# A change to a kernel

A Trainium2 kernel in Tile. Each change is traced through the code before it is run; then its result is given, and at the end why.

## The inputs

From the reference program:

~~~python
kernel_name = 'mk_cond_seq_d4_seqx_r4_11be6b'
~~~

The reference program's inputs, by name, type and shape:

~~~text
x: float32 [16, 256, 288]
cond_1152: float32 [16, 288]
L0_cond_P: float32 [288, 64]
L0_cond_W: float32 [2016, 288]
L0_cond_b: float32 [2016]
L1_cond_W_qkv: float32 [288, 864]
L1_cond_b_qkv: float32 [864]
L1_cond_W_proj: float32 [288, 288]
L1_cond_b_proj: float32 [288]
L1_cond_W_fc1: float32 [288, 1152]
L1_cond_b_fc1: float32 [1152]
L1_cond_W_fc2: float32 [1152, 288]
L1_cond_b_fc2: float32 [288]
L1_cond_W_ada: float32 [288, 1728]
L1_cond_b_ada: float32 [1728]
L2_cond_qkv_w: float32 [288, 864]
L2_cond_qkv_b: float32 [864]
L2_cond_out_w: float32 [288, 288]
L2_cond_out_b: float32 [288]
L2_cond_w1: float32 [288, 1152]
L2_cond_b1: float32 [1152]
L2_cond_w2: float32 [1152, 288]
L2_cond_b2: float32 [288]
L2_cond_ada_w: float32 [288, 1728]
L2_cond_ada_b: float32 [1728]
L3_cond_w_qkv: float32 [288, 864]
L3_cond_b_qkv: float32 [864]
L3_cond_w_proj: float32 [288, 288]
L3_cond_b_proj: float32 [288]
L3_cond_w_fc1: float32 [288, 1152]
L3_cond_b_fc1: float32 [1152]
L3_cond_w_fc2: float32 [1152, 288]
L3_cond_b_fc2: float32 [288]
L3_cond_w_ada: float32 [288, 1728]
L3_cond_b_ada: float32 [1728]
~~~

## The kernel

This version passes the check below. Parts that the changes do not touch are left out, as marked.

~~~python
# ... lines 1 to 3 stand in the diff
from concourse import mybir
from concourse.masks import make_identity
F32 = mybir.dt.float32
F32R = mybir.dt.float32r
BF16 = mybir.dt.bfloat16
F16 = mybir.dt.float16
AF = mybir.ActivationFunctionType
ALU = mybir.AluOpType
AX = mybir.AxisListType
PSUM = bass.MemoryType.PSUM
DRAM = bass.MemoryType.DRAM
C, T, H, HD, FF = 288, 256, 16, 18, 1152
P = 128
SM = 18 ** -0.5
NOSYNC = mybir.DependencyInfo(mybir.DependencyClass.NoSync, mybir.DependencyReason.DATA)
# ... lines 19 to 34 stand in the diff
        E = ctx.enter_context
        self.const = E(tc.tile_pool(name="const", bufs=1))
        self.wp = E(tc.tile_pool(name="wp", bufs=1))
        self.stp = E(tc.tile_pool(name="stp", bufs=2))
        self.xp = E(tc.tile_pool(name="xp", bufs=3))
        self.gp = E(tc.tile_pool(name="gp", bufs=2))
        self.xnp = E(tc.tile_pool(name="xnp", bufs=3))
        self.hp = E(tc.tile_pool(name="hp", bufs=3))
        self.qkp = E(tc.tile_pool(name="qkp", bufs=1))
        self.ep = E(tc.tile_pool(name="ep", bufs=4))
        self.glp = E(tc.tile_pool(name="glp", bufs=1))
# ... lines 46 to 53 stand in the diff
        nc, const = self.nc, self.const
        self.ident = const.tile([P, P], F32, name="ident")
        make_identity(nc, self.ident)
# ... lines 57 to 75 left out
        self.qs, self.ks, self.vv = [], [], []
        for i in range(4):
            q = const.tile([P, 4, T], F32R, name=f"qs{i}")
            k = const.tile([P, 4, T], F32R, name=f"ks{i}")
            v = const.tile([P, 2, H, 56], BF16, name=f"vv{i}") if i < self.NV else None
            self.qs.append(q)
            self.ks.append(k)
            if v is not None:
                self.vv.append(v)
        self.siT = const.tile([P, 3, 16], F32, name="siT")
        sh = [const.tile([P, 2, 5, 32], F32R, name=f"shT{i}") for i in range(2)]
        self.shT = [sh[i % 2] for i in range(self.NL)]
        self.scT = [const.tile([P, 2, 3, 16], F32, name=f"scT{i}") for i in range(self.NL)]
        self.xd = [self.dr.tile([self.NB * T, C], F32, name=f"xd{i}") for i in range(self.NL)]
        self.gd = [self.dr.tile([16, 2, C], F32, name=f"gd{i}") for i in range(self.NL)]
        self.qd = [self.dr.tile([2, 64, 16, T], F32, name=f"qd{i}") for i in range(2)]
    def ones(self):
        o = self.ep.tile([P, 2, T], F32, name="one1", tag="e32")
        i = self.nc.vector.memset(o, 1.0)
        if self.late:
            self.tc.add_manual_dep(i.ins, self.late, NOSYNC, reason="after what others wait for")
# ... lines 97 to 99 left out
        for v in self.vv:
            self.nc.vector.tensor_copy(v[:, :, :, 54:55], self.one.unsqueeze(2).unsqueeze(3).to_broadcast([P, 2, H, 1]))
    def silu(self, cond, Ws):
        self.Ws, nc = Ws, self.nc
        self.L = [dict() for _ in range(self.NL)]
        c = self.stage()[:16, 0:C]
        nc.sync.dma_start(c, cond)
# ... lines 107 to 113 stand in the diff
        nc.vector.tensor_copy(self.siT[0:32, 2, :], ps[0:32, 32:48])
        nc.vector.memset(self.siT[32:33, 2, :], 1.0)
    def stage(self):
        return self.stp.tile([P, 864], F32, name="st", tag="st")
    def split(self, hi, lo, src):
        self.nc.scalar.copy(hi, src)
        self.nc.vector.tensor_sub(lo, src, hi)
    def split_w(self, l, hi, lo, src):
        self.nc.scalar.copy(hi, src)
# ... lines 123 to 138 stand in the diff
        for j in range(6):
            h, a = divmod(j, 3)
            cs = slice(j * C, j * C + C)
            st = self.stage().rearrange("p (k c) -> p k c", k=3)
# ... lines 143 to 154 stand in the diff
                continue
# ... lines 156 to 162 stand in the diff
                nc.vector.tensor_scalar(self.scT[l][:, h, 0:2], v[:, 0:2], 1.0, None, ALU.add)
                for r in rep:
                    nc.vector.tensor_scalar(self.scT[l][r, h, 2], v[0:32, 2], 1.0, None, ALU.add)
                continue
            s4 = self.shT[l][:, h, 0:4].rearrange("p (k a) (d b) -> p k a d b", a=2, d=2)
            s5 = self.shT[l][:, h, 4].rearrange("p (d b) -> p d b", d=2)
            v2, v3 = v[:, 0:2].unsqueeze(2).to_broadcast([P, 2, 2, 16]), v[0:32, 2:3].to_broadcast([32, 2, 16])
            nc.vector.tensor_copy(s4[:, :, 0], v2)
            nc.vector.tensor_sub(s4[:, :, 1], v2, s4[:, :, 0])
            for r in rep:
                nc.vector.tensor_copy(s5[r], v3)
            nc.vector.scalar_tensor_tensor(s5[rep[2]], v3, 1.0, s5[rep[2]], ALU.mult, ALU.subtract)
    def prep_in(self, l, h, w, c0, n, W, b, perm=0):
        nc = self.nc
        cs = slice(c0, c0 + n)
        st = self.stage()[:, 0:3 * n].rearrange("p (k c) -> p k c", k=3)
        nc.sync.dma_start(st[:, 0:2], W[0:256, cs].rearrange("(k p) c -> p k c", p=128))
        for r in range(3):
            nc.sync.dma_start(st[r * 32:r * 32 + 32, 2], W[256:288, cs])
        nc.sync.dma_start(st[96:128, 2], b[cs].unsqueeze(0).to_broadcast([32, n]))
        if perm:
            st = st.rearrange("p k (r a d) -> p k d a r", a=2, d=HD)
            j = c0 // C
            parts = [(w[:, :, o:o + 16 * m].rearrange("p k (d a r) -> p k d a r", a=2, r=8), st[:, :, d:d + m], slice(o, o + 16 * m), slice(16 * d, 16 * d + 16 * m))
                     for o, d, m in ((256 * j, 0, 16), (512 + 32 * j, 16, 2))]
        else:
            parts = [(w[:, :, cs], st, cs, slice(0, n))]
        for wv, sv, _, _ in parts:
            for k in range(2):
# ... lines 192 to 211 stand in the diff
            yield from f(0)
    def weights(self, l, name, shape):
        w = self.L[l].get(name)
        if w is None:
            w = self.L[l][name] = self.L[l - 1][name] if l else self.wp.tile(shape, F32R, name=name, tag=name)
        return w
    def prep_q(self, l):
        wq = self.weights(l, "wq", [P, 5, 3 * C])
        for j in range(2):
            yield from self.prep_in(l, 0, wq, j * C, C, self.Ws[l]["qkv"], self.Ws[l]["b_qkv"], 1)
    def prep_v(self, l):
        wq = self.weights(l, "wq", [P, 5, 3 * C])
        yield from self.prep_in(l, 0, wq, 2 * C, C, self.Ws[l]["qkv"], self.Ws[l]["b_qkv"])
    def prep_o(self, l):
        nc, W = self.nc, self.Ws[l]
        wo = self.weights(l, "wo", [P, 5, C])
        st = self.stage()
        nc.sync.dma_start(st[:, 0:576].rearrange("p (k c) -> p k c", k=2), W["proj"][0:256].rearrange("(k p) c -> p k c", p=128))
        for r in range(3):
            nc.sync.dma_start(st[r * 32:r * 32 + 32, 576:864], W["proj"][256:288])
        nc.sync.dma_start(st[96:128, 576:864], W["b_proj"].unsqueeze(0).to_broadcast([32, C]))
        s3 = st.rearrange("p (k c) -> p k c", k=3)
        w4 = wo[:, 0:4, :].rearrange("p (k a) c -> p k a c", a=2)
        self.split_w(l, w4[:, :, 0], w4[:, :, 1], s3[:, 0:2])
# ... lines 236 to 242 stand in the diff
            yield from self.prep_in(l, 1, w1, 256 * j, 256 if j < 4 else 128, self.Ws[l]["fc1"], self.Ws[l]["b_fc1"])
    def prep_2(self, l):
        nc, W = self.nc, self.Ws[l]
        w2 = self.weights(l, "w2", [P, 2, 9, C])
        w2b = self.weights(l, "w2b", [P, C])
        for k in range(3):
            st = self.stage()
            s3 = st.rearrange("p (k c) -> p k c", k=3)
            nc.sync.dma_start(s3, W["fc2"][k * 384:k * 384 + 384].rearrange("(k p) c -> p k c", p=128))
            self.split_w(l, w2[:, 0, k * 3:k * 3 + 3], w2[:, 1, k * 3:k * 3 + 3], s3)
# ... lines 253 to 264 stand in the diff
                nc.tensor.transpose(p0v[:, k, t * 128:t * 128 + 128], src[:, t, k * 128:k * 128 + 128], self.ident)
        for t in range(2):
            nc.tensor.transpose(p1[:96, t * 128:t * 128 + 128], src[:, t, 256:352], self.ident)
        p1 = p1[:, 0:256]
        if scale is None:
            h4 = hT[:, 0:4].rearrange("p (k a) t -> p k a t", a=2)
            self.split(h4[:, :, 0], h4[:, :, 1], p0v)
            nc.scalar.copy(hT[0:96, 4], p1[0:96])
            nc.vector.scalar_tensor_tensor(hT[64:96, 4], p1[64:96], 1.0, hT[64:96, 4], ALU.mult, ALU.subtract)
        else:
            for k in range(2):
                s = scale[:, k, b:b + 1]
                nc.scalar.activation(hT[:, 2 * k], p0v[:, k], AF.Copy, scale=s)
                nc.vector.scalar_tensor_tensor(hT[:, 2 * k + 1], p0v[:, k], s, hT[:, 2 * k], ALU.mult, ALU.subtract)
            nc.scalar.activation(hT[0:96, 4], p1[0:96], AF.Copy, scale=scale[0:96, 2, b:b + 1])
            nc.vector.scalar_tensor_tensor(hT[64:96, 4], p1[64:96], scale[64:96, 2, b:b + 1], hT[64:96, 4], ALU.mult, ALU.subtract)
        nc.vector.tensor_copy(hT[96:128, 4], self.oh[96:128, b:b + 1].to_broadcast([32, T]))
    def layernorm(self, x):
# ... lines 283 to 292 left out
        xn = self.xnp.tile([P, 2, 352], F32, name="xn", tag="xn")
        nb = self.smp.tile([P, 2], F32, name="nb")
        nc.vector.scalar_tensor_tensor(nb, mv[:, :, 0], -1.0, rs, ALU.mult, ALU.mult)
        for t in range(2):
            nc.scalar.activation(xn[:, t, 0:288], x[:, t], AF.Identity, bias=nb[:, t:t + 1], scale=rs[:, t:t + 1])
        self.rep3(xn)
        return xn
    def rep3(self, xn):
        self.nc.vector.tensor_copy(xn[:, :, 288:352].rearrange("p t (r c) -> p t r c", r=2),
                                   xn[:, :, 256:288].unsqueeze(2).to_broadcast([P, 2, 2, 32]))
    def s1(self, g):
        nc, b, l = self.nc, g["b"], g["l"]
        x = g.get("xt")
        if x is None:
            x = self.xp.tile([P, 2, C], F32, name="x", tag="x", bufs=2)
            nc.sync.dma_start(x, self.xsrc(l)[b * T:b * T + T].rearrange("(t p) c -> p t c", p=128))
# ... lines 309 to 315 stand in the diff
        qk = [self.qkp.tile([P, 5, T], F32R, name=f"qk{i}", tag=f"qk{i}") for i in range(2)]
# ... lines 317 to 323 stand in the diff
                    nc.tensor.matmul(ps[:r, m * 256:m * 256 + 256], L["wq"][:, k, c0:c0 + r], hT[:, a], start=i == 0, stop=i == 6)
            psv = ps[:r, 0:mn * 256].rearrange("p (m t) -> p m t", m=mn)
            self.split(qk[0][:r, m0:m0 + mn], qk[1][:r, m0:m0 + mn], psv)
# ... lines 327 to 330 left out
    def store_rows(self, qd, hl, j, m0):
        v = qd[0:54].rearrange("(i d) x t -> i (d x) t", i=3)
        for i, src in enumerate(hl):
            at = ((slice(0, 3, 2), slice(1, 2)), (slice(0, 2), slice(2, 3)))[j][i]
            n = 2 - i
            if m0 < 4:
                dst = v[at, 0:256].rearrange("i (m p) t -> p i m t", p=128)
                src = src[:, m0:m0 + 2]
                for k in range(n):
                    self.nc.sync.dma_start(dst[:, k], src)
            else:
                for k in range(n):
                    self.nc.sync.dma_start(v[at, 256:288][k], src[32 * j:32 * j + 32, 4])
    def s1v(self, g):
# ... lines 345 to 351 stand in the diff
            r1 = self.tmp.tile([P, H, HD], F32, name="r1", tag="t1", bufs=4)
            nc.scalar.copy(vv[:, t, :, 0:18], pv)
            nc.vector.tensor_sub(r1, pv, vv[:, t, :, 0:18])
            nc.scalar.copy(vv[:, t, :, 18:36], r1)
            nc.gpsimd.tensor_sub(vv[:, t, :, 36:54], r1, vv[:, t, :, 18:36])
            yield
    def stacks(self, g, half):
        j = (g["i"] % 2) * 2 + half
        return self.qs[j], self.ks[j]
    def load_stacks(self, g):
        v = self.qd[g["i"] % 2].rearrange("j r (a hf p) t -> j a hf r (p t)", a=2, hf=2)
        for half in range(2):
            for par in range(2):
                for j, dst in enumerate(self.stacks(g, half)):
                    self.nc.sync.dma_start(dst.bitcast(F32)[64 * par:64 * par + 64].rearrange("r p t -> r (p t)"), v[j, par, half])
            yield
    def s2(self, g):
        nc = self.nc
        for p in range(8):
# ... lines 371 to 384 stand in the diff
                for par in range(2):
                    nc.sync.dma_start(qs.bitcast(F32)[64 * par + 54:64 * par + 55].rearrange("o p (q t) -> o (p q) t", q=2), nm[8 * par:8 * par + 8].bitcast(F32))
# ... lines 387 to 417 stand in the diff
                pf = po.rearrange("p q h c -> p (q h) c")
                nc.vector.tensor_reduce(s.rearrange("p q h d -> p (q h) d"), pf[:, :, 0:54].rearrange("p h (a d) -> p h d a", a=3), AX.X, ALU.add)
                nc.vector.reciprocal(rc, po[:, :, :, 54])
                ov = o[:, :, (p // 2) * 72:(p // 2) * 72 + 72].rearrange("p q (h d) -> p q h d", h=4)
                nc.gpsimd.tensor_mul(ov, s, rc.unsqueeze(3).to_broadcast([P, 2, 4, HD]))
            if p == 7:
                self.rep3(o)
# ... lines 425 to 431 stand in the diff
        nc.vector.tensor_mul(d, ps, gt)
        (nc.gpsimd if e in self.POOL_ADD else nc.vector).tensor_add(g["x"][:, t], g["x"][:, t], d)
    def gate(self, g, h):
        gt = self.gp.tile([P, C], F32, name="gt", tag="gt")
        self.nc.sync.dma_start(gt, self.gd[g["l"]][g["b"], h].unsqueeze(0).to_broadcast([P, C]))
        return gt
    def s4(self, g):
        b = g["b"]
        x = g["x"] = self.xp.tile([P, 2, C], F32, name="xr", tag="xr", bufs=2)
# ... lines 441 to 447 stand in the diff
            yield
    def s5a(self, g):
        L = self.L[g["l"]]
# ... lines 451 to 464 stand in the diff
                    nc.tensor.matmul(ps[:, m * 256:m * 256 + 256], L["w1"][:, k, c0:c0 + 128], hT[:, a], start=i == 0, stop=i == 6)
            psv = ps[:, 0:mn * 256].rearrange("p (m t) -> p m t", m=mn)
# ... lines 467 to 471 left out
    def s6(self, g):
        nc, b = self.nc, g["b"]
        gh, gl, L = g["gh"], g["gl"], self.L[g["l"]]
        gt = self.gate(g, 1)
        for t in range(2):
            s = slice(t * 128, t * 128 + 128)
            mm = [(self.ohr[96:128, b:b + 1].to_broadcast([32, 128]), L["w2b"][96:128])]
            for k in range(9):
                mm += [(gh[:, k, s], L["w2"][:, 0, k]), (gh[:, k, s], L["w2"][:, 1, k]), (gl[:, k, s], L["w2"][:, 0, k])]
# ... lines 481 to 484 left out
    def act(self, kind, g, ins):
        if kind != self.run_kind:
            self.run_kind, self.run_prev, self.run_cur = kind, self.run_cur, []
        if self.run_prev:
            self.tc.add_manual_dep(ins.ins, self.run_prev[-1].ins.name, NOSYNC, reason="table runs")
# ... lines 490 to 497 stand in the diff
        return self.out if l == self.NL - 1 else self.xd[l + 1]
    def run(self, out):
        self.out = out
        gs = []
        for l in range(self.NL):
            for b in range(self.NB):
# ... lines 504 to 556 stand in the diff
class Stream:
    def __init__(self, fn, n, lead, sub, gs):
        self.fn, self.n, self.lead, self.sub, self.gs = fn, n, lead, sub, gs
    def start(self, first):
        self.p = (first + self.lead) * self.n + self.sub
    def done(self):
        return self.p >= self.n * len(self.gs)
    def step(self):
        i, k = divmod(self.p, self.n)
        self.p += 1
        if not 0 <= i < len(self.gs):
            return None
        g = self.gs[i]
        if k == 0:
            self.gen = self.fn(g)
        r = next(self.gen, 0)
        self.k = k
        if k == self.n - 1:
            assert next(self.gen, 0) == 0
        return g
class Kern(Net):
    NSQ = 6
    LAG = 7
    def l0_setup(self, ctx, x, P_, Wp, bp):
        self.x_in, self.P_, self.Wp, self.bp = x, P_, Wp, bp
        self.UT = self.const.tile([P, C], F32, name="UT")
# ... lines 583 to 589 stand in the diff
        up = self.xp.tile([P, 8, 64], F32, name="up", tag="x", bufs=2)
        vd = self.dr.tile([16, 2048], F32, name="vd")
        sp = self.xnp.tile([P, 5, 16], F32R, name="sp", tag="xn")
        si2 = self.gp.tile([P, 16], F32, name="si2", tag="gt")
        s4 = sp[:, 0:4].rearrange("p (k a) b -> p k a b", a=2)
        nc.scalar.copy(s4[:, :, 0], self.siT[:, 0:2])
        nc.vector.tensor_sub(s4[:, :, 1], self.siT[:, 0:2], s4[:, :, 0])
# ... lines 597 to 601 left out
        sk = self.xnp.tile([P, 2, 64], F32, name="sk", tag="xn")
# ... lines 603 to 613 left out
        def spread(dst, src):
            for par in range(2):
                for o, c, h in ((0, 0, 0), (0, 32, 1), (32, 32, 0)):
# ... lines 617 to 623 stand in the diff
            for hf in range(2):
                ch = slice(hf * 1024, hf * 1024 + 1024)
# ... lines 626 to 630 left out
            for j in range(4):
                c = slice(j * 512, j * 512 + 512)
                pj = ps[j][0:16]
                if k < 2:
                    nc.scalar.copy(ws[:, 0, c], w[:, c])
                    (nc.vector if j == 3 else nc.gpsimd).tensor_sub(ws[:, 1, c], w[:, c], ws[:, 0, c])
                    for i, (x, y) in enumerate(((0, 0), (1, 0), (0, 1))):
                        nc.tensor.matmul(pj, sp[:, 2 * k + x], ws[:, y, c], start=k + i == 0, stop=False)
                else:
                    nc.scalar.copy(ws[0:96, 0, c], w[0:96, c])
                    (nc.vector if j % 2 else nc.gpsimd).tensor_sub(ws[32:64, 0, c], w[32:64, c], ws[32:64, 0, c])
                    nc.tensor.matmul(pj, sp[0:96, 4], ws[0:96, 0, c], start=False, stop=True)
# ... lines 643 to 648 left out
        spread(up, lambda par, h: vd[:, h * 1024:h * 1024 + 1024].rearrange("(r a) (i j) -> a i r j", a=2, i=32)[par])
# ... lines 650 to 652 left out
        for hf in range(2):
            pt = self.pp(hf)
            for r in range(4):
                nc.tensor.transpose(pt[:64, r * 128:r * 128 + 128], up[:, hf * 4 + r, :], self.ident)
            pv = pt[0:64].rearrange("p (r a i) -> p r a i", r=4, a=2)
            for par in range(2):
                s = slice(64 * par, 64 * par + 64)
                nc.vector.tensor_sub(A[s, hf * 4:hf * 4 + 4], up[s, hf * 4:hf * 4 + 4], pv[:, :, par])
        self.A = A
    def expm(self):
# ... lines 663 to 665 left out
        yield from self.skew()
        self.skewed = True
        A = self.A
        big = lambda: self.hp.tile([P, 8, 2, 64], F32, name="s", tag="hT")
# ... lines 670 to 675 left out
        def blocks(bd, src, h):
            for par in range(2):
                r = slice(64 * par, 64 * par + 64)
                nc.scalar.copy(bd[r, h, 64 * par:64 * par + 64], src[r])
        def prod(bd, rhs, w, use):
            last = None
            for i, h in enumerate(halves):
                ps = self.pp(i)
                for k in range(4):
                    nc.tensor.matmul(ps[:, k * w:k * w + w], bd[:, h.start + k], rhs[:, h.start + k], start=True, stop=True)
                    yield
                    if k == 1 and last:
                        use(*last)
                last = h, ps[:, 0:4 * w].rearrange("p (i w) -> p i w", i=4)
            use(*last)
# ... lines 691 to 693 left out
        for h in halves:
            nc.scalar.mul(x[:, h], A[:, h], 2.0 ** -n)
            blocks(bds[0], x[:, h], h)
        def use(h, ps):
            nc.scalar.mul(y[:, h], ps, -1.0)
            blocks(bds[1], y[:, h], h)
        yield from prod(bds[0], x, 64, use)
        def use(h, ps):
# ... lines 702 to 706 left out
        yield from prod(bds[1], y, 64, use)
        def use(h, ps):
            stt(asc[0][:, h], ps[:, :, 0:64], 6 / 5040, asc[0][:, h])
            stt(asc[1][:, h], ps[:, :, 64:128], 24 / 40320, asc[1][:, h])
        yield from prod(bds[2], bsc.rearrange("p r a j -> p r (a j)"), 128, use)
        def use(h, ps):
            stt(s[:, h, 0], ps, -1 / 6, x[:, h])
            blocks(bds[2], s[:, h, 0], h)
        yield from prod(bds[0], asc[0], 64, use)
        yield from prod(bds[1], asc[1], 64, lambda h, ps: stt(s[:, h, 1], ps, 1 / 12, y[:, h]))
        for k in range(n):
            t = big()
            def use(h, ps):
# ... lines 720 to 724 left out
            yield from prod(bds[(k + 1) % 2 if k else 2], s.rearrange("p r a j -> p r (a j)"), 128, use)
            s = t
        nc.vector.scalar_tensor_tensor(self.ET, s[:, :, 0], -(2.0 ** n), s[:, :, 1], ALU.mult, ALU.add)
    def qr(self):
        nc = self.nc
        LAG, BL = self.LAG, 4
        qb = self.xp.tile([P, 7, 64], F32, name="qb", tag="xr", bufs=2)
# ... lines 732 to 738 stand in the diff
        i64 = self.ident[0:64, 0:64]
        nc.vector.tensor_copy(S[:, 0], g[:64, 0:64])
        nc.vector.tensor_copy(S[:, 1], i64)
        qt = [self.tmp.tile([64, C], F32, name=f"qt{i}", tag="t1", bufs=4) for i in range(4)]
        ri, sg = qt[0][:, 0:64], qt[1][:, 0:64]
        rs, scr, sn = qt[2][:, 0:128].rearrange("p (a j) -> p a j", a=2), qt[2][:, 128:192], qt[2][:, 192:256]
        rq, sq = rs[:, 0], rs[:, 1]
        Tt = qt[3][:, 0:64]
        qc = self.xp.tile([64, 2, 64], F32, name="qc", tag="xr", bufs=2)
        msk, Wm = qc[:, 0], qc[:, 1]
# ... lines 749 to 755 stand in the diff
        nc.scalar.copy(Tt, ps[:64, 0:64])
        c2 = self.smp.tile([64, 2, BL], F32, name="c2", bufs=1)
        nc.vector.memset(c2[:, 0], 0.5)
        nc.vector.memset(c2[:, 1], -0.5)
        u = [self.smp.tile([64, 1], F32, name=f"u{i}", bufs=1) for i in range(6)]
        Sf = S.rearrange("p a j -> p (a j)")
# ... lines 762 to 782 left out
        def elim(j):
# ... lines 784 to 789 left out
            stt(Sf[:, j + 1:j + 65], b[:64, 1:65], u[1], Sf[:, j + 1:j + 65], ALU.mult, ALU.add)
            if j % BL == BL - 1:
# ... lines 792 to 798 stand in the diff
                for f in both:
                    next(f)
            yield
        kd = self.smp.tile([64, 1], F32, name="kd", bufs=1)
        nc.vector.tensor_mul(scr, sg, rq)
# ... lines 804 to 818 stand in the diff
        self.late = nc.vector.tensor_copy(self.U[0:32, 2], w[0:32, 128:192]).ins.name
    def s0(self, g):
        if g["l"]:
            return
        nc, b = self.nc, g["b"]
        par = b % 2
# ... lines 825 to 837 stand in the diff
                nc.tensor.transpose(p0v[:, k, t * 128:t * 128 + 128], xt[:, t, k * 128:k * 128 + 128], self.ident)
            nc.tensor.transpose(p1[:32, t * 128:t * 128 + 128], xt[:, t, 256:288], self.ident)
        xT = self.xnp.tile([P, 2, 352], F32, name="xT", tag="xn")
        xT1 = self.tmp.tile([32, T], F32, name="xT1", tag="t1", bufs=4)
# ... lines 842 to 848 stand in the diff
        zT = self.tmp.tile([64, T], F32, name="zT", tag="t1", bufs=4)
# ... lines 850 to 856 stand in the diff
                nc.sync.dma_start(self.xd[0][b * T:b * T + T].rearrange("(t p) c -> p t c", p=128), xt)
            yield
    PLAN = "00221112111101110010202222222220222222212122222222222222222032222122122322222222", "00110000000101101111111111111111111111011310111111111311211111113111111111111111"
    MAN = (0, 1)
    def before(self):
        a, b, c = self.q, self.expm(), self.prep()
        E = mybir.EngineType
        with self.tc.manual_schedule(engines={(E.PE, E.DVE, E.Activation, E.Pool)[i] for i in self.MAN}) if self.MAN else self.tc.high_priority(0):
            for m, n in zip(*self.PLAN):
                with self.tc.high_priority():
                    next(a, 0)
                for g, r in ((b, m), (c, n)):
                    for _ in range(int(r)):
                        next(g, 0)
            for g in (a, b, c):
                drain(g)
    def whole(self, ctx, cond, x, P_, Wp, bp, Ws, out):
        self.l0_setup(ctx, x, P_, Wp, bp)
        self.q = self.qr()
        next(self.q)
# ... lines 877 to 885 left out
def kernel(**inputs):
    from contextlib import ExitStack
    import numpy as np
    import concourse.bacc as bacc
    from concourse.bass_utils import run_bass_kernel_spmd
# ... lines 891 to 897 left out
    B = x.shape[0]
    give("x", x.reshape(B * T, C))
    give("cond", np.asarray(inputs["cond_1152"]))
    give("P", np.asarray(inputs["L0_cond_P"]))
    W, b = np.asarray(inputs["L0_cond_W"]), np.asarray(inputs["L0_cond_b"])
# ... lines 903 to 905 left out
    Wp, bp = np.zeros((C, 2048), W.dtype), np.zeros(2048, b.dtype)
    Wp[:, at], bp[at] = W.T, b
# ... lines 908 to 914 left out
    out = nc.dram_tensor("out_0_dram", (B * T, C), F32, kind="ExternalOutput").ap()
    with tile.TileContext(nc, schedule_with_timeline_sim=True) as tc:
        with ExitStack() as ctx:
            net = Kern(ctx, tc, B, len(Ws))
            net.whole(ctx, args["cond"], args["x"], args["P"], args["Wp"], args["bp"], Ws, out)
    r = run_bass_kernel_spmd(nc, [arrays], core_ids=[0])
    return np.asarray(r.results[0]["out_0_dram"]).reshape(B, T, C)
~~~

## The check

Each version is built for the chip and then run in the instruction-level simulator with its race detector on. The run must end, and the outputs must be finite and agree with the reference within bounds. A version can fail by a data race, a semaphore race, a deadlock, NaN or inf, wrong values, a read of memory that it has not written, or a refusal by the build. The simulator fills memory that was never written with NaN and refuses most reads of bytes that still belong to an earlier tile. Tile gives a tile its slot at its first write; tiles of one tag take their slots in the order in which the code first writes them, while other ready work may be reordered; a deadlock over slots is found when the kernel is built. The race detector takes semaphore waits and drains, with what follows from them, as order. Queue order serves between TensorE's matmuls and transposes, except in the row-tile case below; on another engine it does not order a compute instruction's write after an earlier compute instruction's read, whatever the distance. It also counts as data races, when nothing orders them, two engines on one PSUM bank and 32-partition quadrant, reads included; two matmuls from different row tiles of one tiling mode into one bank and quadrant; and two Pool instructions in which different Q7 cores both read or both write the same 16 partitions, the cores being counted from each operand's start partition. A wait on an engine's compute instruction covers its earlier compute instructions. Most reads of SBUF or PSUM bytes last written under another tensor's name are refused, padding included.

## Change 1, to the kernel above

~~~diff
--- before.py
+++ after.py
@@ -1,3 +1,4 @@
+from contextlib import ExitStack
 from itertools import chain
 import concourse.bass as bass
 import concourse.tile as tile
@@ -19,16 +20,16 @@
 class Net:
     NV = 3
     late = None
-    ORDER = "G Q Z D B Q A O Q Z O B A O V Z B A P V B Z N L B F B Z A P A L A F B B N A G G A G G"
-    LEAD = dict(P=(3, 0), Q=(2, 0), V=(1, 1), L=(1, 1), A=(1, 0), B=(0, 0), O=(-1, 0), N=(-1, 0), G=(-2, 4), F=(-2, 0), Z=(4, 0))
-    ORDER0, S0 = "D Q G Z B Q O Q Z B A O B V V A P L O B B A Z F Z P B L N Z A B B F N A A G G A A G G", 12
-    BANKS = dict(a=2, b=2, o=2, g=2)
-    BANK = dict(Qt="g", Ot="g", Nt="o", Q="g", V="g", A="a", M="a", B="b", W="g", F="g", G="g", Zf="g", Zt="g", Zz="g", Zd="g", prep="a")
-    BANK0 = dict(Qt="g", Ot="g", Nt="o", Q="g", V="g", A="a", M="a", B="b", W="a", F="g", G="g", Zf="g", Zt="g", Zz="g", Zd="a", prep="a")
+    ORDER = ("S A O Q Z Z  S A W O Q  S A W O Q V Z  S A W F Z L  S A W V N P  S A W F L Z"
+             "  S A W N D  S A W D  G P G W G G G")
+    LEAD = dict(P=(3, 0), Q=(2, 0), V=(2, 0), L=(2, 0), A=(1, 0), S=(0, 0), W=(0, 0), O=(-1, 0), N=(-1, 0), G=(-1, 0), F=(-2, 0), Z=(4, 0))
+    BANKS0 = dict(a=2, b=2, o=2, g=2)
+    BANKS = dict(b=2, o=2, g=4)
     DVE_LO = (1, 5, 10, 12)
     POOL_ADD = (0, 2, 3)
     GROUP = False
-    RATE, RATE0, DN = 1, 1, 3
+    RATE = 1
+    MANUAL = ("PE",)
     def __init__(self, ctx, tc, NB, NL):
         self.tc, self.nc, self.NB, self.NL = tc, tc.nc, NB, NL
         nc = self.nc
@@ -46,8 +47,9 @@
         self.smp = E(tc.tile_pool(name="smp", bufs=2))
         self.tmp = E(tc.tile_pool(name="tmp", bufs=2))
         self.dr = E(tc.tile_pool(name="dr", bufs=1, space=DRAM))
-        self.ps = {k: E(tc.tile_pool(name=f"ps_{k}", bufs=n, space=PSUM)) for k, n in self.BANKS.items()}
-        self.bk = self.BANK
+        self.pctx = ExitStack()
+        self.ps = {k: self.pctx.enter_context(tc.tile_pool(name=f"ps_{k}", bufs=n, space=PSUM)) for k, n in self.BANKS0.items()}
+        self.E = E
         self.run_kind, self.run_prev, self.run_cur = None, [], []
         self.consts()
     def consts(self):
@@ -107,7 +109,7 @@
         s = self.stage()[:16, 0:C]
         nc.scalar.activation(s, c, AF.Sigmoid)
         nc.vector.tensor_mul(s, s, c)
-        ps = self.bank("Q")
+        ps = self.bank()
         for k, (o, n) in enumerate(((0, 128), (128, 128), (256, 32))):
             nc.tensor.transpose(ps[:n, k * 16:k * 16 + 16], s[:, o:o + n], self.ident[:16, :16])
         nc.vector.tensor_copy(self.siT[:, 0:2, :], ps[:, 0:32].rearrange("p (k b) -> p k b", k=2))
@@ -123,16 +125,13 @@
         self.sub_w(l, lo, src, hi)
     def sub_w(self, l, lo, src, hi):
         (self.nc.vector if l else self.nc.gpsimd).tensor_sub(lo, src, hi)
-    def bank(self, use, k=None):
-        k = k or self.bk[use]
+    def bank(self, k="g"):
         return self.ps[k].tile([P, 512], F32, name=k, tag=k)
-    def spare(self, l):
-        return self.bank("prep") if l else self.bank(None, "b")
     def bias_rows(self, dst, src):
         o = src.start_partition()
         self.nc.scalar.activation(dst, src, AF.Copy, scale=self.msgn[o:o + 32])
-        yield
         self.nc.vector.scalar_tensor_tensor(dst, src, self.m2[o:o + 32], dst, ALU.mult, ALU.add)
+    DELAY = 6
     def prep_ada(self, l):
         nc, W = self.nc, self.Ws[l]
         i16 = self.ident[:16, :16]
@@ -143,12 +142,15 @@
             nc.sync.dma_start(st[:, 0:2], W["ada"][0:256, cs].rearrange("(k p) c -> p k c", p=128))
             nc.sync.dma_start(st[0:32, 2], W["ada"][256:288, cs])
             nc.sync.dma_start(st[32:33, 2], W["b_ada"][cs].unsqueeze(0))
-            ps = self.spare(l)
+            for _ in range(self.DELAY if l else 0):
+                yield
+            ps = self.bank() if l else self.bank("b")
             if a == 2:
                 for c in (slice(0, 144), slice(144, 288)):
                     for k, n in enumerate((128, 128, 33)):
                         nc.tensor.matmul(ps[:16, c], self.siT[:n, k, :], st[:n, k, c], start=k == 0, stop=k == 2)
-                        yield
+                        if not l:
+                            yield
                 ad = self.smp.tile([16, C], F32, name="ad")
                 nc.scalar.copy(ad, ps[:16, 0:C])
                 nc.sync.dma_start(self.gd[l][:, h, :], ad)
@@ -156,7 +158,8 @@
             for i, (o, m) in enumerate(((0, 128), (128, 128), (256, 32))):
                 for k, n in enumerate((128, 128, 33)):
                     nc.tensor.matmul(ps[:m, i * 16:i * 16 + 16], st[:n, k, o:o + m], self.siT[:n, k, :], start=k == 0, stop=k == 2)
-                    yield
+                    if not l:
+                        yield
             v = ps[:, 0:48].rearrange("p (k b) -> p k b", k=3)
             rep = [slice(32 * r, 32 * r + 32) for r in range(3)]
             if a == 1:
@@ -192,20 +195,19 @@
                 self.split_w(l, wv[:, 2 * k], wv[:, 2 * k + 1], sv[:, k])
             nc.scalar.copy(wv[0:96, 4], sv[0:96, 2])
             self.sub_w(l, wv[32:64, 4], sv[32:64, 2], wv[32:64, 4])
-        yield
-        ps = self.spare(l)[0:32, 0:n]
+        for _ in range(self.DELAY if self.ps.get("a") is None else 1):
+            yield
+        ps = (self.bank() if self.ps.get("a") is None else self.bank("b"))[0:32, 0:n]
         for _, _, ws, pc in parts:
             for i, (a, k) in enumerate(self.KW):
                 r = 96 if k == 4 else 128
                 nc.tensor.matmul(ps[:, pc], self.shT[l][:r, h, a], w[:r, k, ws], start=i == 0, stop=i == 6)
-                if i % 2:
+                if i % 2 and "a" in self.ps:
                     yield
         pv = ps.rearrange("p (d a r) -> p d a r", a=2, d=HD) if perm else ps
-        yield
         nc.vector.tensor_add(pv, pv, st[96:128, 2])
-        yield
         for _, _, ws, pc in parts:
-            yield from self.bias_rows(w[96:128, 4, ws], ps[:, pc])
+            self.bias_rows(w[96:128, 4, ws], ps[:, pc])
         yield
     def prep(self):
         for f in (self.prep_ada, self.prep_q, self.prep_v):
@@ -236,7 +238,8 @@
         yield
         nc.scalar.copy(wo[0:96, 4], s3[0:96, 2])
         self.sub_w(l, wo[32:64, 4], s3[32:64, 2], wo[32:64, 4])
-        yield from self.bias_rows(wo[96:128, 4], s3[96:128, 2])
+        self.bias_rows(wo[96:128, 4], s3[96:128, 2])
+        yield
     def prep_1(self, l, js=range(5)):
         w1 = self.weights(l, "w1", [P, 5, FF])
         for j in js:
@@ -253,12 +256,13 @@
             yield
         st = self.stage()
         nc.sync.dma_start(st[96:128, 0:C], W["b_fc2"].unsqueeze(0).to_broadcast([32, C]))
-        yield from self.bias_rows(w2b[96:128], st[96:128, 0:C])
+        self.bias_rows(w2b[96:128], st[96:128, 0:C])
+        yield
     KW = ((0, 0), (0, 1), (1, 0), (2, 2), (2, 3), (3, 2), (4, 4))
-    def transposed(self, use, src, hT, scale=None, b=0):
-        nc = self.nc
-        p0 = self.bank(use)
-        p1 = self.bank(use)
+    def transposed(self, src, hT, scale=None, b=0):
+        nc = self.nc
+        p0 = self.bank()
+        p1 = self.bank()
         p0v = p0.rearrange("p (k t) -> p k t", k=2)
         for k in range(2):
             for t in range(2):
@@ -309,7 +313,7 @@
         xn = self.layernorm(x)
         yield
         hT = g["hq"] = self.hp.tile([P, 5, T], F32R, name="hT", tag="hT")
-        self.transposed("Qt", xn, hT, self.scT[l][:, 0], b)
+        self.transposed(xn, hT, self.scT[l][:, 0], b)
         yield
     def s1q(self, g):
         nc, L, hT = self.nc, self.L[g["l"]], g["hq"]
@@ -317,7 +321,7 @@
         qd = self.qd[g["i"] % 2]
         for m0, mn in ((0, 2), (2, 2), (4, 1)):
             r = 128 if m0 < 4 else 64
-            ps = self.bank("Q")
+            ps = self.bank()
             for m in range(mn):
                 c0 = 128 * (m0 + m)
                 for i, (a, k) in enumerate(self.KW):
@@ -345,7 +349,7 @@
         nc, L, hT = self.nc, self.L[g["l"]], g["hq"]
         vv = self.vv[g["i"] % self.NV]
         for t in range(2):
-            ps = self.bank("V")[:, 0:C]
+            ps = self.bank()[:, 0:C]
             for i, (a, k) in enumerate(self.KW):
                 nc.tensor.matmul(ps, hT[:, a, t * 128:t * 128 + 128], L["wq"][:, k, 576:864], start=i == 0, stop=i == 6)
             pv = ps.rearrange("p (h d) -> p h d", h=H)
@@ -371,14 +375,15 @@
             qs, ks = self.stacks(g, p // 4)
             if p % 4 == 0:
                 mx = self.smp.tile([P, 2, 4, 2], F32, name="mx")
-            for par in range(2):
-                ps = self.bank("A")
-                r = 64 * par
-                for qt in range(2):
+            both = [self.bank() for _ in range(2)]
+            for qt in range(2):
+                for par, ps in enumerate(both):
+                    r = 64 * par
                     nc.tensor.matmul(ps[:, qt * 256:qt * 256 + 256], qs[r:r + 54, p % 4, qt * 128:qt * 128 + 128], ks[r:r + 54, p % 4, :], start=True, stop=True)
+            for par, ps in enumerate(both):
                 nc.vector.tensor_reduce(mx[:, par, p % 4, :], ps.rearrange("p (q k) -> p q k", q=2), AX.X, ALU.max)
             if p % 4 == 3:
-                pt = self.bank("M")
+                pt = self.bank()
                 nc.tensor.transpose(pt[:16, 0:128], mx.rearrange("p a b c -> p (a b c)"), self.ident)
                 nm = self.smp.tile([16, 128], F32R, name="nm")
                 nc.vector.tensor_scalar(nm, pt[:16, 0:128], -1.0, None, ALU.mult)
@@ -387,31 +392,35 @@
             yield
     def s3(self, g):
         nc = self.nc
-        vv = self.vv[g["i"] % self.NV]
-        o = g["o"] = self.xnp.tile([P, 2, 352], F32, name="o", tag="xn")
+        g["pv"] = {}
         for p in range(8):
             qs, ks = self.stacks(g, p // 4)
-            if p % 2 == 0:
-                po = self.bank(None, "o").rearrange("p (q h c) -> p q h c", q=2, h=4)
-            pv = []
-            for par in range(2):
-                r = 64 * par
+            pv = g["pv"][p] = []
+            both = [self.bank("b") for _ in range(2)]
+            for kt in range(2):
+                for par, ps in enumerate(both):
+                    r = 64 * par
+                    nc.tensor.matmul(ps[:, kt * 256:kt * 256 + 256], ks[r:r + 55, p % 4, kt * 128:kt * 128 + 128], qs[r:r + 55, p % 4, :], start=True, stop=True)
+            for par, ps in enumerate(both):
                 h = 2 * p + par
-                ps = self.bank("B")
-                for kt in range(2):
-                    nc.tensor.matmul(ps[:, kt * 256:kt * 256 + 256], ks[r:r + 55, p % 4, kt * 128:kt * 128 + 128], qs[r:r + 55, p % 4, :], start=True, stop=True)
                 e32 = self.ep.tile([P, 2, T], F32, name="e32")
                 self.act("exp", g, nc.scalar.activation(e32.rearrange("p k q -> p (k q)"), ps, AF.Exp, scale=SM))
                 ehi = e32.bitcast(BF16).rearrange("p k (q two) -> p k q two", two=2)[:, :, :, 1]
                 elo = self.ep.tile([P, 2, T], F16, name="elo")
                 (nc.vector if h in self.DVE_LO else nc.gpsimd).tensor_sub(elo, e32, ehi)
                 pv.append((h, ehi, elo))
-                if par or not self.GROUP:
-                    for h, ehi, elo in pv:
-                        for qt in range(2):
-                            for n, e in enumerate((ehi, ehi, elo, elo)):
-                                nc.tensor.matmul(po[:, qt, h % 4, 0:55], e[:, n % 2, qt * 128:qt * 128 + 128], vv[:, n % 2, h, 0:55], start=n == 0, stop=n == 3)
-                    pv = []
+            yield
+    def s3w(self, g):
+        nc = self.nc
+        vv = self.vv[g["i"] % self.NV]
+        o = g["o"] = self.xnp.tile([P, 2, 352], F32, name="o", tag="xn")
+        for p in range(8):
+            if p % 2 == 0:
+                po = self.bank("o").rearrange("p (q h c) -> p q h c", q=2, h=4)
+            for h, ehi, elo in g["pv"].pop(p):
+                for qt in range(2):
+                    for n, e in enumerate((ehi, ehi, elo, elo)):
+                        nc.tensor.matmul(po[:, qt, h % 4, 0:55], e[:, n % 2, qt * 128:qt * 128 + 128], vv[:, n % 2, h, 0:55], start=n == 0, stop=n == 3)
             if p % 2 == 1:
                 s = self.tmp.tile([P, 2, 4, HD], F32, name="osum", tag="t1", bufs=4)
                 rc = self.smp.tile([P, 2, 4], F32, name="rc")
@@ -425,7 +434,7 @@
             yield
     def out_gemm(self, g, gt, t, mm, e):
         nc = self.nc
-        ps = self.bank("WF"[e // 2])[:, 0:C]
+        ps = self.bank()[:, 0:C]
         for i, (a, w) in enumerate(mm):
             nc.tensor.matmul(ps, a, w, start=i == 0, stop=i == len(mm) - 1)
         d = self.tmp.tile([P, C], F32, name="dlt", tag="t1", bufs=4)
@@ -441,7 +450,7 @@
         self.nc.sync.dma_start(x, self.xsrc(g["l"])[b * T:b * T + T].rearrange("(t p) c -> p t c", p=128))
         gt = self.gate(g, 0)
         oT = self.hp.tile([P, 5, T], F32R, name="hT", tag="hT")
-        self.transposed("Ot", g["o"], oT, None, g["b"])
+        self.transposed(g["o"], oT, None, g["b"])
         yield
         for t in range(2):
             self.out_gemm(g, gt, t, [(oT[:, a, t * 128:t * 128 + 128], self.L[g["l"]]["wo"][:, k]) for a, k in self.KW], t)
@@ -451,14 +460,14 @@
         xn = self.layernorm(g["x"])
         yield
         hT = g["hT"] = self.hp.tile([P, 5, T], F32R, name="hT", tag="hT")
-        self.transposed("Nt", xn, hT, self.scT[g["l"]][:, 1], g["b"])
+        self.transposed(xn, hT, self.scT[g["l"]][:, 1], g["b"])
         yield
     def s5(self, g):
         nc, L, hT = self.nc, self.L[g["l"]], g["hT"]
         gh = g["gh"] = self.glp.tile([P, 9, T], F32R, name="gh")
         gl = g["gl"] = self.glp.tile([P, 9, T], F32R, name="gl")
         for m0, mn in ((0, 2), (2, 2), (4, 2), (6, 2), (8, 1)):
-            ps = self.bank("G")
+            ps = self.bank()
             for m in range(mn):
                 c0 = 128 * (m0 + m)
                 for i, (a, k) in enumerate(self.KW):
@@ -490,8 +499,6 @@
         self.run_cur.append(ins)
     def s0(self, g):
         return iter(())
-    def setup(self):
-        pass
     def xsrc(self, l):
         return self.xd[l]
     def xdst(self, l):
@@ -504,53 +511,50 @@
                 gs.append(dict(l=l, b=b, i=len(gs)))
         n = len(gs)
         G = self.G = lambda i: gs[i] if 0 <= i < n else None
-        def st(f, i):
-            g = G(i)
-            return f(g) if g is not None else iter(())
-        self.setup()
         self.ones()
-        streams = {k: Stream(f, n, lead, sub, gs) for k, (f, n, lead, sub) in dict(
-            P=(self.s1, 2, *self.LEAD["P"]), Q=(self.s1q, 3, *self.LEAD["Q"]), V=(self.s1v, 2, *self.LEAD["V"]),
-            L=(self.load_stacks, 2, *self.LEAD["L"]), A=(self.s2, 8, *self.LEAD["A"]), B=(self.s3, 8, *self.LEAD["B"]),
-            O=(self.s4, 3, *self.LEAD["O"]), N=(self.s5a, 2, *self.LEAD["N"]), G=(self.s5, 5, *self.LEAD["G"]),
-            F=(self.s6, 2, *self.LEAD["F"]), Z=(self.s0, 5, *self.LEAD["Z"])).items()}
+        self.pctx.close()
+        self.ps = {k: self.E(self.tc.tile_pool(name=f"ps_{k}2", bufs=n, space=PSUM)) for k, n in self.BANKS.items()}
+        streams = {k: Stream(f, n, *self.LEAD[k], gs) for k, (f, n) in dict(
+            P=(self.s1, 2), Q=(self.s1q, 3), V=(self.s1v, 2), L=(self.load_stacks, 2), A=(self.s2, 8), S=(self.s3, 8),
+            W=(self.s3w, 8), O=(self.s4, 3), N=(self.s5a, 2), G=(self.s5, 5), F=(self.s6, 2), Z=(self.s0, 5)).items()}
         first = -max(x.lead for x in streams.values()) - 1
         for x in streams.values():
             x.start(first)
-        orders = [o.split() for o in (self.ORDER0 or self.ORDER, self.ORDER)]
-        s = first
+        order = self.ORDER.split()
         late = {("O", 1): self.prep_o(0), **{("G", k): self.prep_1(0, (k,)) for k in range(5)}, ("F", 0): self.prep_2(0)}
         adas = chain.from_iterable(self.prep_ada(l) for l in range(1, self.NL))
-        while not all(x.done() for k, x in streams.items() if k != "Z"):
-            self.bk, order = (self.BANK0 or self.BANK, orders[0]) if s < self.S0 else (self.BANK, orders[1])
-            for tok in order:
-                if tok == "D":
-                    for _ in range(self.DN if s >= 0 else 0):
-                        next(adas, 0)
-                    continue
-                x = streams[tok]
-                drain(late.pop((tok, x.p % x.n), ()) if x.p >= 0 else ())
-                g = x.step()
-                for _ in range(self.RATE if s >= 0 else self.RATE0):
-                    k = next(iter(late), None)
-                    if k and next(late[k], 0) == 0:
-                        del late[k]
-                if g is None or g["b"] < self.NB - 1 or g["l"] + 1 == self.NL:
-                    continue
-                l, k = g["l"] + 1, x.k
-                if tok == "Q" and k == 2:
-                    if l == 1:
-                        drain(adas)
-                    late["Q", 0] = self.prep_q(l)
-                elif tok == "V" and k == 1:
-                    late["V", 0] = self.prep_v(l)
-                elif tok == "O" and k == 2:
-                    late["O", 1] = self.prep_o(l)
-                elif tok == "G":
-                    late["G", k] = self.prep_1(l, (k,))
-                elif tok == "F" and k == 1:
-                    late["F", 0] = self.prep_2(l)
-            s += 1
+        E = mybir.EngineType
+        with self.tc.manual_schedule(engines={getattr(E, e) for e in self.MANUAL}):
+            while not all(x.done() for k, x in streams.items() if k != "Z"):
+                for tok in order:
+                    self.part(streams, tok, late, adas)
+    def part(self, streams, tok, late, adas):
+        if tok == "D":
+            if not late:
+                next(adas, 0)
+            return
+        x = streams[tok]
+        drain(late.pop((tok, x.p % x.n), ()) if x.p >= 0 else ())
+        g = x.step()
+        for _ in range(self.RATE if x.p > 0 else 0):
+            k = next(iter(late), None)
+            if k and next(late[k], 0) == 0:
+                del late[k]
+        if g is None or g["b"] < self.NB - 1 or g["l"] + 1 == self.NL:
+            return
+        l, k = g["l"] + 1, x.k
+        if tok == "Q" and k == 2:
+            if l == 1:
+                drain(adas)
+            late["Q", 0] = self.prep_q(l)
+        elif tok == "V" and k == 1:
+            late["V", 0] = self.prep_v(l)
+        elif tok == "O" and k == 2:
+            late["O", 1] = self.prep_o(l)
+        elif tok == "G":
+            late["G", k] = self.prep_1(l, (k,))
+        elif tok == "F" and k == 1:
+            late["F", 0] = self.prep_2(l)
 def drain(gen):
     for _ in gen:
         pass
@@ -583,7 +587,7 @@
         self.U = self.const.tile([P, 3, 64], F32, name="U")
         self.ET = self.const.tile([P, 8, 64], F32, name="ET")
     def pp(self, i):
-        return self.bank(None, "a")
+        return self.bank("a")
     def skew(self):
         nc = self.nc
         A = self.xp.tile([P, 8, 64], F32, name="A", tag="x", bufs=2)
@@ -617,7 +621,7 @@
                     nc.sync.dma_start(dst[64 * par + o:64 * par + o + 32, :, c:c + 32], src(par, h))
         spread(bu, lambda par, h: self.bp[h * 1024:h * 1024 + 1024].rearrange("(i a j) -> i a j", a=1, j=32))
         nc.vector.tensor_mul(bu, bu, msk)
-        ps = [self.pp(0), self.pp(1), self.bank(None, "g"), self.bank(None, "o")]
+        ps = [self.pp(0), self.pp(1), self.bank(), self.bank("o")]
         for k in range(3):
             w = self.glp.tile([P, 2048], F32, name="wsk", tag=("gh", "gl")[k % 2])
             ws = self.wp.tile([P, 2, 2048], F32R, name="wss", tag=("w1", "w2")[k % 2])
@@ -732,7 +736,7 @@
         p3 = qb[:, 0:3]
         nc.sync.dma_start(p3[:, 0:2], self.P_[0:256].rearrange("(k p) c -> p k c", p=128))
         nc.sync.dma_start(p3[0:32, 2], self.P_[256:288])
-        g = self.bank(None, "o")
+        g = self.bank("o")
         for k, n in enumerate((128, 128, 32)):
             nc.tensor.matmul(g[:64, 0:64], p3[:n, k], p3[:n, k], start=k == 0, stop=k == 2)
         S = qb[0:64, 3:5]
@@ -749,7 +753,7 @@
         nc.gpsimd.memset(msk, -1.0)
         nc.gpsimd.affine_select(msk, msk, pattern=[[-1, 64]], compare_op=ALU.is_gt, fill=0.0, base=0, channel_multiplier=1)
         PT = self.gp.tile([64, C], F32, name="PT", tag="gt")
-        ps = self.bank(None, "g")
+        ps = self.bank()
         for k, n in enumerate((128, 128, 32)):
             nc.tensor.transpose(ps[:64, k * 128:k * 128 + n], p3[:n, k], self.ident[:n, :n])
         nc.scalar.copy(PT, ps[:64, 0:288])
@@ -792,7 +796,7 @@
                 norms(j)
             yield
         yield
-        a, b = self.bank(None, "g"), self.bank(None, "o")
+        a, b = self.bank(), self.bank("o")
         for i in range(64 + LAG):
             both = [f(j) for f, j in ((signs, i - LAG), (elim, i)) if 0 <= j < 64]
             for _ in range(4):
@@ -804,15 +808,15 @@
         nc.vector.tensor_mul(scr, scr, i64)
         nc.vector.tensor_reduce(kd, scr, AX.X, ALU.add)
         nc.vector.tensor_scalar(Wm, S[:, 1], kd, -2.0, ALU.mult, ALU.mult)
-        w = self.bank(None, "o")
+        w = self.bank("o")
         nc.tensor.transpose(w[:64, 0:64], Wm, i64)
         WT = qb[0:64, 5:7]
         for a in range(2):
             nc.vector.tensor_copy(WT[:, a], w[:64, 0:64])
-        w = self.bank(None, "o")
+        w = self.bank("o")
         nc.tensor.matmul(w[:, 0:288], WT.rearrange("p a c -> p (a c)"), PT, start=True, stop=True)
         nc.scalar.copy(self.UT, w[:, 0:288])
-        w = self.bank(None, "o")
+        w = self.bank("o")
         for k, n in enumerate((128, 128, 32)):
             nc.tensor.matmul(w[:n, k * 64:k * 64 + 64], PT[:, k * 128:k * 128 + n], WT[:, 0], start=True, stop=True)
         nc.vector.tensor_copy(self.U[:, 0:2], w[:, 0:128].rearrange("p (k c) -> p k c", k=2))
@@ -825,13 +829,13 @@
         r = slice(64 * par, 64 * par + 64)
         xt = g["xt"] = self.xp.tile([P, 2, C], F32, name="x", tag="x", bufs=2)
         nc.sync.dma_start(xt, self.x_in[b * T:b * T + T].rearrange("(t p) c -> p t c", p=128))
-        fp = self.bank("Zf")
+        fp = self.bank()
         nc.tensor.matmul(fp[:64, 0:C], self.ET[r, b // 2], self.UT[r], start=True, stop=True)
         F = self.tmp.tile([64, C], F32, name="Fb", tag="t1", bufs=4)
         nc.scalar.copy(F, fp[:64, 0:C])
         yield
-        p0 = self.bank("Zt")
-        p1 = self.bank("Zt")
+        p0 = self.bank()
+        p1 = self.bank()
         p0v = p0.rearrange("p (k t) -> p k t", k=2)
         for t in range(2):
             for k in range(2):
@@ -842,7 +846,7 @@
         nc.scalar.copy(xT[:, :, 0:T], p0v)
         nc.vector.tensor_copy(xT1, p1[:32, 0:T])
         yield
-        z = self.bank("Zz")
+        z = self.bank()
         for k in range(2):
             nc.tensor.matmul(z[:64, 0:T], self.U[:, k], xT[:, k, 0:T], start=k == 0, stop=False)
         nc.tensor.matmul(z[:64, 0:T], self.U[0:32, 2], xT1, start=False, stop=True)
@@ -850,7 +854,7 @@
         nc.scalar.copy(zT, z[:64, 0:T])
         yield
         for t in range(2):
-            d = self.bank("Zd")
+            d = self.bank()
             nc.tensor.matmul(d[:, 0:C], zT[:, t * 128:t * 128 + 128], F, start=True, stop=True)
             nc.vector.tensor_add(xt[:, t], xt[:, t], d[:, 0:C])
             if t == 1:
~~~

### Trace

1. Hunks, in order.
- Import and class constants: new `ORDER` with `S`/`W` replacing `B`, new `LEAD`, `BANKS0` (8 banks) and `BANKS` (b=2, o=2, g=4), `MANUAL`.
- `__init__`: PSUM pools go into `pctx`, to be closed later.
- `silu`, `bank`, `bias_rows`, `transposed`: bank tag defaults to `g`; `bias_rows` is no longer a generator.
- `prep_ada`, `prep_in`: `DELAY` yields, bank `g` or `b`; `prep_o`, `prep_2`: a plain `bias_rows` call, then a `yield`.
- `s1`, `s1q`, `s1v`, `s2`, `out_gemm`, `s4`, `s5a`, `s5`, `s0`: banks from `g`; `s2` interleaves two row tiles over two banks.
- `s3` is split into `s3` (scores, exp, split) and `s3w` (the product with `vv`).
- `run`: closes `pctx`, opens new pools, orders TensorE manually, moves the token logic to `part`.
- `pp`, `skew`, `qr`: spelling of the bank calls.

2. PSUM space. Before `run`, 2+2+2+2 = 8 banks; after it, 2+2+4 = 8. `self.pctx.close()` comes before the new pools, so both fit the eight banks per partition. `prep_in` tests `self.ps.get("a") is None`, and `a` is absent afterwards, so it then takes `g`. `pp` uses `a`, and its visible callers belong to the setup. The call lines in `whole` (877 to 885) are left out.

3. Token counts per pass of `ORDER`: S 8, A 8, W 7 + 1 = 8, O 3, Q 3, Z 2+1+1+1 = 5, V 2, F 2, L 2, N 2, P 2, G 5. They match the step counts n, so every stream advances by exactly one group per round, and the `sub` of every entry in `LEAD` is 0. In round s, S and W serve group s, A serves s+1, Q, V and L serve s+2, P serves s+3.

4. Do the exp tiles fit 4 slots? `s3` writes two `e32` and two `elo` per step. The order is S0, S1, W0, S2, W1, ..., S7, W6, then W7. At most two pairs are unread at any time, so four slots: S2 needs the slots that W0 has read, and W0 precedes S2 in the TensorE order. That closes without a cycle.

5. Two row tiles in `s2` and `s3`: `for par, ps in enumerate(both)` gives rows 0 and 64 a bank each. The PSUM page in the Trainium skill warns that different row tiles writing one bank collide; here each row tile keeps its own bank, so the interleaving is allowed.

6. `xn` tag, three slots. xT lives from the second Z (part 1) to the third Z (part 3); `o` from W1 (part 3) to the next O0; xn of N from part 5 to 7; xn of P from part 5 to the tail. The maximum is o, N, P = 3. `hT`: hq from the tail P to the second V in part 5, oT from O0 to O2, N's hT from part 7 to the last G; three suffice. `x`: Z0 allocates before the earlier one is read at P in part 5, so two live, two slots.

7. `st` tag, two slots. A generator suspended in `DELAY` holds one, and a drained one passes its tiles through the other. D runs `adas` only `if not late`, and `drain(adas)` comes before `late["Q", 0]` of layer 1. No third holder shows.

8. Stacks. `stacks` returns `j = (g["i"] % 2) * 2 + half`, so groups s and s+2 share the same four tiles (qs and ks, halves 0 and 1). L in round s loads group s+2: does it overwrite what S of group s still reads?
- `load_stacks` yields once per half, and `L=(2, 0)` starts at k = 0, so the first L of a round loads half 0 and the second loads half 1.
- `s3` reads `self.stacks(g, p // 4)`: p = 0..3 half 0, p = 4..7 half 1.
- Parts of `ORDER`: part 1 S p=0; part 2 p=1; part 3 p=2; part 4 "S A W F Z L" p=3, then L half 0; part 5 p=4; part 6 "S A W F L Z" p=5, then L half 1; part 7 "S A W N D" p=6; part 8 "S A W D" p=7.
- Half 0 is safe: S p=3 comes before it. Half 1 is not: p=6 and p=7 are traced after `nc.sync.dma_start(dst.bitcast(F32)[64 * par:64 * par + 64]...)` has replaced the tile.

9. Numbers for round 0. S is on group 0 and reads qs[0], qs[1] and ks[0], ks[1]. L is on group 2: j = 0 and 1, the same tiles. After S p=5, qs[1] and ks[1] receive group 2's rows, which Q stored in the same round (parts 1 to 3). S p=6 and p=7, heads 12 to 15 of group 0, then form scores from queries and keys of group 2, while `s3w` still multiplies by `self.vv[0 % 3]`, group 0's values. A middle round repeats this for each s as long as s+2 exists; the last two rounds have no L group (`step` returns None) and stay right.

10. Does anything restore the order? Tile takes dependencies from program order, so the load waits for p=5's reads and p=6's matmul waits for the load: it is synchronised, only on the wrong contents. No race is thus reported for it. The former `L=(1, 1)` made the first L half 1 of s+1 and the second L half 0 of s+2, which no longer holds with `(2, 0)`.

11. Could this turn into NaN instead? The reload also covers row 54 of qs, which held the negated row maximum (`nm` written in `s2`). Heads 12 to 15 then use whatever `qd` holds in row 54, initialised in left-out lines. The scores scaled by `SM` are exponentiated without the right shift; overflow to inf would need large scores, which nothing printed suggests. The division by the row sum keeps the result finite otherwise.

12. Weighing. Slots, banks and row tiles close on the printed lines. The reload of half 1 before S p=6 and p=7 happens on every schedule, since it is fixed by trace order. It should build and run, and give heads 12 to 15 of nearly every group the attention weights of the group two later. The forecast is finite but wrong output; inf or NaN is the smaller alternative through the missing shift.

Verdict before the run: it gives wrong values (chance of passing: 4 in 100).

### Result

The version produced NaN or inf.

~~~text
NonfiniteError: the PE array's copy of I-2719's weights has 693 nonfinite elements, 4.229736328125%
~~~

## Trying a fix

Steps 8 and 9 found it, and step 11 named the missing shift. The message fits an exp tile: 693 of 128 × 128 elements are nonfinite, so I-2719 likely multiplies overflowed `ehi` or `elo`. Restoring `L=(1, 1)` delays each half-1 load one round, past S p=7.

~~~diff
--- before.py
+++ after.py
@@ -23,5 +23,5 @@
     ORDER = ("S A O Q Z Z  S A W O Q  S A W O Q V Z  S A W F Z L  S A W V N P  S A W F L Z"
              "  S A W N D  S A W D  G P G W G G G")
-    LEAD = dict(P=(3, 0), Q=(2, 0), V=(2, 0), L=(2, 0), A=(1, 0), S=(0, 0), W=(0, 0), O=(-1, 0), N=(-1, 0), G=(-1, 0), F=(-2, 0), Z=(4, 0))
+    LEAD = dict(P=(3, 0), Q=(2, 0), V=(2, 0), L=(1, 1), A=(1, 0), S=(0, 0), W=(0, 0), O=(-1, 0), N=(-1, 0), G=(-1, 0), F=(-2, 0), Z=(4, 0))
     BANKS0 = dict(a=2, b=2, o=2, g=2)
     BANKS = dict(b=2, o=2, g=4)
~~~

In round s, part 4 now loads half 1 of group s+1, before A p=4 in part 5. Part 6 loads half 0 of group s+2, after S p=3 and after Q stored it. The two `qd` buffers still suffice, because Q overwrites the older one only in the next round. No tile or bank is added. The remaining risk is a later slot or numeric fault hidden until now. Chance of passing: 85 in 100.

The patched version passed the check.

The pass confirms that no group's half-1 stacks may be reloaded before its S p=7. It does not show which operand I-2719 held, and the patched version was not run on a chip. The patch cures the fault and keeps the split, the new order and the banks. It gives up the one-round-earlier half-1 load, which now stands one part before A p=4. Another place to mend would be `ORDER`: with `L=(2, 0)` kept, the second L could stand after the S of part 8.

## Why change 1 failed

Tile keeps trace order for a reused tile, so a load into shared stacks must be traced after the last read of the old group. Before the change, `L=(1, 1)` gave the first L half 1 of the next group, whose tiles were already free, and the second L half 0 of the group after it, past p=3.

The nonfinite values need no fp32 overflow. `elo` is F16: the remainder `e32 - ehi`, below 2^-7 of `e32`, can pass 65504 once `e32` exceeds about 8 million, an exponent near 16. Other stationary operands share the shape of `e[:, n % 2, ...]`, such as `hT` slices in `s1v`, so `elo` is only the likely one. What `qd` holds in row 54, and so the shift that these heads got, is set in left-out lines.

A chip would be harmed too: the waits order the load before p=6, so wrong queries and keys would be used there; whether F16 overflows alike is not run.

The trace in hindsight. Steps 8 to 10 found the cause. Step 11 went wrong: "overflow to inf would need large scores, which nothing printed suggests" weighed only the fp32 exponential, and "The division by the row sum keeps the result finite" assumed finite terms. The range of `elo = self.ep.tile([P, 2, T], F16, name="elo")` was not tested. Without the right shift, an exponent near 16 can be enough there, against about 88 for fp32, and an infinite weight reaches TensorE in `s3w` before any division. That would have put NaN or inf level with or above wrong values in step 12, which ranked it as "the smaller alternative". The patched version moves only the L stream, and its pass agrees with the counts of steps 3 and 8.

To carry over. When a change moves a prefetch into shared tiles, count the reads of the old contents still to come after it. If the lost row is a softmax shift, test the range of the narrowest dtype after the exponential.
